# Two layers of cross-attention, each followed by a routed expert network

A Trainium2 kernel in raw Bass, and a series of changes to it. Each change is traced through the code, then its result is given.

The kernel runs two layers over 2048 tokens; each has an attention phase (`attention0`, `attention1`) followed by `experts`. Every phase is a set of per-engine programs inside `nc.Block()`, and counting semaphores such as `s["enc_tp"]` or `s["hid_t_ready"]` order each producer against its consumer and each reader against the next overwrite. In `experts` a first block normalises the tokens, computes gate logits and builds routing tables, and a later block runs `NB` = 39 blocks of 128 routed rows through three lanes of `xg`, `rows` and `y`. The pool gathers rows and scatters results with accumulating DMAs, the tensor engine transposes and multiplies, the scalar engine applies the activation function, and the vector engine evicts PSUM and scales by the gate. Loops count their waits from the block number, often with a semaphore seeded by `sem_inc` so that the first trips pass.

## The inputs

The reference program's inputs, by name, type and shape:

~~~text
x: float32 [4, 512, 256]
ctx_1024: float32 [4, 1024, 256]
mask_BxSxS2_bf1: bool [4, 512, 1024]
L0_xattn_w_sim: float32 [768]
L0_xattn_b_sim: float32 [1]
L0_xattn_W_qv: float32 [1024, 256]
L0_xattn_b_qv: float32 [256]
L0_ffn_gate_w: float32 [12, 256]
L0_ffn_expert_bias: float32 [12]
L0_ffn_w1: float32 [8, 512, 256]
L0_ffn_w2: float32 [8, 256, 512]
L1_xattn_Wq: float32 [256, 256]
L1_xattn_Wkv: float32 [256, 512]
L1_xattn_Wo: float32 [256, 256]
L1_ffn_Wg: float32 [256, 8]
L1_ffn_alpha: float32 [8]
L1_ffn_ln_w: float32 [8, 256]
L1_ffn_ln_b: float32 [8, 256]
L1_ffn_fc1_w: float32 [8, 256, 1024]
L1_ffn_fc1_b: float32 [8, 1024]
L1_ffn_fc2_w: float32 [8, 1024, 256]
L1_ffn_fc2_b: float32 [8, 256]
~~~

## The kernel

This version passes the check below. Parts that the changes do not touch are left out, as marked.

~~~python
from contextlib import ExitStack
import numpy as np
import concourse.bass as bass
from concourse import mybir
F32 = mybir.dt.float32
BF16 = mybir.dt.bfloat16
I32 = mybir.dt.int32
U8 = mybir.dt.uint8
ALU = mybir.AluOpType
ACT = mybir.ActivationFunctionType
AX = mybir.AxisListType
ds = bass.ds
P = 128
B, S, D = 4, 512, 256
M = 1024
T = B * S // P
TB = S // P
KD = D // P
JC = M // P
H, HD = 4, 64
E = 8
NB = (2 * T * P - E) // P + E
NBX = NB + 1
EPS = 1e-5
BIG = 3e38
LANES = 3
C_IDENT = 0
C_ONES = C_IDENT + P
C_BEFORE = C_ONES + P
C_ROW = C_BEFORE + P
C_TOKEN = C_ROW + P
C_PAD = C_TOKEN + T
C_ZERO = C_PAD + 1
C_EPS = C_ZERO + 1
C_THR = C_EPS + 1
C_BLK = C_THR + T
C_EXP = C_BLK + NBX
C_END = C_EXP + 12 * T
# ... lines 39 to 41 left out
    c[:, C_IDENT:C_IDENT + P] = np.eye(P)
    c[:, C_ONES:C_ONES + P] = 1
    c[:, C_BEFORE:C_BEFORE + P] = p[:, None] < p[None, :]
    c[:, C_ROW:C_ROW + P] = p[None, :]
    c[:, C_TOKEN:C_TOKEN + T] = p[:, None] + P * np.arange(T)[None, :] + 1
    c[:, C_PAD] = T * P + p + 1
    c[:, C_EPS] = EPS
    c[:, C_THR:C_THR + T] = P * np.arange(T)
    c[:, C_BLK:C_BLK + NBX] = np.arange(NBX)
    c[:, C_EXP:C_END] = np.repeat(np.arange(12), T)[None, :]
    return c
def apart(m, eng):
    eng.sem_inc(m.s_apart[eng is m.nc.vector], 1)
class Mem:
    pass
def load_phase(nc, m, dram):
    s_in = m.s_const
    with nc.Block() as block:
        @block.sync
        def _(sp):
            sp.dma_start(m.x[:], dram["x"].rearrange("(t p) d -> p t d", p=P)).then_inc(s_in, 16)
            sp.dma_start(m.const[:], dram["const"]).then_inc(s_in, 16)
            sp.wait_ge(s_in, 32)
def layer_norm_stats(nc, m, tag):
    s_st = m.sem(f"{tag}_bn_done")
    s_v = m.sem(f"{tag}_stat_step")
    s_sq = m.sem(f"{tag}_sqrt_done")
    with nc.Block() as block:
        @block.vector
        def _(dve):
            with dve.Fori(0, T) as g:
                nc.vector.bn_stats(m.bn[:, ds(g, 1), :].rearrange("p a s -> p (a s)"),
                                   m.x[:, ds(g, 1), :].rearrange("p a d -> p (a d)")).then_inc(s_st, 1)
            dve.wait_ge(s_st, T)
            mean_e, m2_e, mean_o, m2_o = (m.bn[:, :, k] for k in (1, 2, 4, 5))
            nc.vector.tensor_tensor(m.mean2[:], mean_e, mean_o, ALU.add).then_inc(s_v, 1)
            nc.vector.tensor_tensor(m.diff[:], mean_e, mean_o, ALU.subtract).then_inc(s_v, 1)
            nc.vector.tensor_tensor(m.m2[:], m2_e, m2_o, ALU.add).then_inc(s_v, 1)
            dve.wait_ge(s_v, 3)
            nc.vector.tensor_scalar(m.mean[:], m.mean2[:], 0.5, None, ALU.mult).then_inc(s_v, 1)
            nc.vector.scalar_tensor_tensor(m.dd[:], m.diff[:], 0.25, m.diff[:], ALU.mult, ALU.mult).then_inc(s_v, 1)
            dve.wait_ge(s_v, 5)
            nc.vector.scalar_tensor_tensor(m.var[:], m.m2[:], 1.0 / D, m.dd[:], ALU.mult, ALU.add).then_inc(s_v, 1)
            dve.wait_ge(s_sq, 1)
            nc.vector.reciprocal(m.rstd[:], m.std[:]).then_inc(s_v, 1)
        @block.scalar
        def _(act):
            act.wait_ge(s_v, 6)
            nc.scalar.activation(m.std[:], m.var[:], ACT.Sqrt, bias=m.const[:, C_EPS:C_EPS + 1]).then_inc(s_sq, 1)
def normalise(nc, m, out, g):
    return nc.vector.tensor_scalar(out, m.x[:, ds(g, 1), :].rearrange("p a d -> p (a d)"),
                                   m.mean[:, ds(g, 1)], m.rstd[:, ds(g, 1)], ALU.subtract, ALU.mult)
def attention0(nc, m, dram):
    with ExitStack() as ctx:
        sb = lambda n, s, d=F32: ctx.enter_context(nc.sbuf_tensor("a_" + n, s, d))
        ps = lambda n, s: ctx.enter_context(nc.psum_tensor("a_" + n, s, F32))
        enc = [sb(f"enc{q}", [P, TB, D]) for q in range(2)]
        enc_t = [sb(f"enc_t{q}", [P, KD, S]) for q in range(2)]
        u_t = [sb(f"u_t{q}", [P, KD, S]) for q in range(2)]
        ctx_t = [sb(f"ctx_t{q}", [P, KD, M]) for q in range(2)]
        ctx_n = [sb(f"ctx_n{q}", [P, JC, D]) for q in range(2)]
        prob = [sb(f"prob{q}", [P, M]) for q in range(2)]
        prob_t = sb("prob_t", [P, JC, S])
        hq_t = sb("hq_t", [P, KD, S])
        prod_t = sb("prod_t", [P, KD, S])
        wqv = sb("wqv", [P, 4 * KD, D])
        wenc = sb("wenc", [P, KD, D])
# ... lines 109 to 117 left out
        ngmax = sb("ngmax", [P, 1])
        bexp = sb("bexp", [P, TB])
        bsum = sb("bsum", [P, 1])
        binv = sb("binv", [P, 1])
        hc = sb("hc", [P, KD])
        upd = sb("upd", [P, TB, D])
        sc = [ps(f"sc{q}", [P, M]) for q in range(2)]
        tp = [ps(f"tp{q}", [P, S]) for q in range(2)]
        av = [ps(f"av{q}", [P, S]) for q in range(2)]
        small, proj = sc[0], sc[1]
        ident = m.const[:, C_IDENT:C_IDENT + P]
        ones = m.const[:, C_ONES:C_ONES + P]
        names = ("w_in enc_ready enc_tp enc_t_ready u_t_ready ctx_free qk_done max_done "
                 "exp_done inv_done prob_ready tp_lo tp_hi ev_lo ev_hi av_done hq_a hq_d prod_ready a_done "
                 "mtot_ready mrow_ready mrow_tp ngmax1_ready ngmax_bc ngmax_ready bexp_ready hc_done "
                 "binv_ready hc_ready wenc_ready proj_done upd_half upd_ready x_ready").split()
        s = {n: m.sem("a_" + n) for n in names}
        ctx_t_in = [m.sem(f"a_ctx_t_in{q}") for q in range(2)]
        ctx_n_in = [m.sem(f"a_ctx_n_in{q}") for q in range(2)]
        with nc.Block() as block:
            @block.sync
            def _(sp):
                sp.dma_start(wsim[:], dram["w_sim"]).then_inc(s["w_in"], 16)
                sp.dma_start(bsim[:], dram["b_sim"].partition_broadcast(P)).then_inc(s["w_in"], 16)
                sp.dma_start(wqv[:], dram["W_qv"].rearrange("(c p) d -> p c d", p=P)).then_inc(s["w_in"], 16)
                sp.dma_start(bqv[:], dram["b_qv"].partition_broadcast(P)).then_inc(s["w_in"], 16)
                for b in range(B):
                    if b >= 2:
                        sp.wait_ge(s["av_done"], KD * (b - 1))
                    sp.dma_start(ctx_t[b % 2][:], dram["ctx_t"][:, b * M:(b + 1) * M]
                                 .rearrange("(k p) j -> p k j", p=P)).then_inc(ctx_t_in[b % 2], 16)
                    sp.dma_start(ctx_n[b % 2][:], dram["ctx"][b * M:(b + 1) * M, :]
                                 .rearrange("(j p) d -> p j d", p=P)).then_inc(ctx_n_in[b % 2], 16)
                for e in range(E):
                    sp.dma_start(m.w1_0[:, e, :, :], dram["w1_0"][e].rearrange("(k p) f -> p k f", p=P)).then_inc(m.s_w0, 16)
                    sp.dma_start(m.w2_0[:, e, :, :], dram["w2_0"][e].rearrange("(c p) d -> p c d", p=P)).then_inc(m.s_w0, 16)
            @block.tensor
            def _(pe):
                pe.wait_ge(s["w_in"], 64)
                with pe.Fori(0, B // 2) as pair:
                    for q in range(2):
                        b, g0 = pair * 2 + q, pair * (2 * TB) + q * TB
                        pe.wait_ge(s["enc_ready"], g0 + TB)
                        pe.wait_ge(s["hq_a"], b + 1)
                        pe.wait_ge(s["hq_d"], b + 1)
                        for k in range(KD):
                            for t in range(TB):
                                mm = nc.tensor.transpose(av[k][:, t * P:(t + 1) * P],
                                                         enc[q][:, t, k * P:(k + 1) * P], ident)
                            mm.then_inc(s["enc_tp"], 1)
                        pe.wait_ge(ctx_t_in[q], pair * 16 + 16)
                        pe.wait_ge(s["u_t_ready"], b * KD + KD)
                        pe.wait_ge(s["enc_t_ready"], b * KD + KD)
                        def scores(t):
                            pe.wait_ge(s["exp_done"], g0 + t + 1)
                            if t == 1:
                                pe.wait_ge(s["upd_ready"], b + 1)
                            for half in range(2):
                                for k in range(KD):
                                    mm = nc.tensor.matmul(sc[t % 2][:, half * 512:(half + 1) * 512],
                                                          u_t[q][:, k, t * P:(t + 1) * P],
                                                          ctx_t[q][:, k, half * 512:(half + 1) * 512],
                                                          start=(k == 0), stop=(k == KD - 1))
                            mm.then_inc(s["qk_done"], 1)
                        def turn(t):
                            pe.wait_ge(s["prob_ready"], g0 + t + 1)
# ... lines 184 to 205 left out
                        nc.tensor.transpose(small[0:1, 8:8 + P], mrow[:], ident).then_inc(s["mrow_tp"], 1)
                        pe.wait_ge(ctx_n_in[q], pair * 16 + 16)
                        pe.wait_ge(s["ev_lo"], g0 + TB + 1)
                        pe.wait_ge(s["ev_hi"], g0 + TB + 2)
# ... lines 210 to 238 left out
            def _(act):
                act.sem_inc(s["exp_done"], 2)
                act.sem_inc(s["ev_lo"], 1)
                act.sem_inc(s["hq_a"], 1)
                with act.Fori(0, B // 2) as pair:
                    for q in range(2):
                        b, g0 = pair * 2 + q, pair * (2 * TB) + q * TB
                        for k in range(KD):
                            act.wait_ge(s["enc_tp"], b * KD + k + 1)
                            nc.scalar.activation(enc_t[q][:, k, :], av[k][:], ACT.Copy).then_inc(s["enc_t_ready"], 1)
                        for t in range(TB):
                            g = g0 + t
                            act.wait_ge(s["max_done"], g + 1)
                            act.wait_ge(s["ev_hi"], g + 1)
                            nc.scalar.activation(prob[t % 2][:], sc[t % 2][:], ACT.Exp, bias=nmax[:, ds(g, 1)],
                                                 accum_out=rsum[:, ds(g, 1)]).then_inc(s["exp_done"], 1)
                            if t:
                                act.wait_ge(s["tp_lo"], g)
                                nc.scalar.activation(prob_t[:, 0:JC // 2, (t - 1) * P:t * P],
                                                     tp[0][:].rearrange("p (j i) -> p j i", i=P),
                                                     ACT.Copy).then_inc(s["ev_lo"], 1)
                        act.wait_ge(s["tp_lo"], g0 + TB)
                        nc.scalar.activation(prob_t[:, 0:JC // 2, (TB - 1) * P:TB * P],
                                             tp[0][:].rearrange("p (j i) -> p j i", i=P), ACT.Copy).then_inc(s["ev_lo"], 1)
                        act.wait_ge(s["ngmax_ready"], b + 1)
                        nc.scalar.activation(bexp[:], mtot[:], ACT.Exp, bias=ngmax[:],
                                             accum_out=bsum[:]).then_inc(s["bexp_ready"], 1)
                        act.wait_ge(s["av_done"], b * KD + 1)
                        nc.scalar.activation(hq_t[:, 0, :], av[0][:], ACT.Copy).then_inc(s["hq_a"], 1)
            @block.vector
            def _(dve):
                dve.sem_inc(s["ev_hi"], 2)
                dve.sem_inc(s["hq_d"], 1)
                dve.sem_inc(s["upd_ready"], 1)
                dve.sem_inc(s["x_ready"], 1)
                dve.wait_ge(s["w_in"], 64)
                with dve.Fori(0, B // 2) as pair:
                    for q in range(2):
                        b, g0 = pair * 2 + q, pair * (2 * TB) + q * TB
                        for t in range(TB):
                            normalise(nc, m, enc[q][:, t, :], g0 + t).then_inc(s["enc_ready"], 1)
                        for k in range(KD):
                            dve.wait_ge(s["enc_t_ready"], b * KD + k + 1)
                            nc.vector.tensor_scalar(u_t[q][:, k, :], enc_t[q][:, k, :], wsim[:, 2 * KD + k:2 * KD + k + 1],
                                                    wsim[:, KD + k:KD + k + 1], ALU.mult, ALU.add).then_inc(s["u_t_ready"], 1)
                        def maximum(t):
                            dve.wait_ge(s["qk_done"], g0 + t + 1)
                            nc.vector.tensor_reduce(nmax[:, ds(g0 + t, 1)], sc[t % 2][:], AX.X, ALU.max,
                                                    negate=True).then_inc(s["max_done"], 1)
                        def scale(t):
                            dve.wait_ge(s["exp_done"], g0 + t + 3)
                            nc.vector.reciprocal(rinv[:, ds(g0 + t, 1)], rsum[:, ds(g0 + t, 1)]).then_inc(s["inv_done"], 1)
                            dve.wait_ge(s["inv_done"], g0 + t + 1)
                            nc.vector.tensor_scalar(prob[t % 2][:], prob[t % 2][:], rinv[:, ds(g0 + t, 1)], None,
                                                    ALU.mult).then_inc(s["prob_ready"], 1)
                        def evict(t):
                            dve.wait_ge(s["tp_hi"], g0 + t + 1)
                            nc.vector.tensor_copy(prob_t[:, JC // 2:JC, t * P:(t + 1) * P],
                                                  tp[1][:].rearrange("p (j i) -> p j i", i=P)).then_inc(s["ev_hi"], 1)
# ... lines 298 to 304 left out
                        dve.wait_ge(s["a_done"], b + 1)
                        dve.wait_ge(s["max_done"], g0 + TB)
                        nc.vector.scalar_tensor_tensor(mtot[:], small[:, 0:TB], bsim[:, 0:1], nmax[:, ds(g0, TB)],
                                                       ALU.add, ALU.subtract).then_inc(s["mtot_ready"], 1)
# ... lines 309 to 316 left out
                        dve.wait_ge(s["av_done"], b * KD + 2)
                        nc.vector.tensor_copy(hq_t[:, 1, :], av[1][:]).then_inc(s["hq_d"], 1)
                        dve.wait_ge(s["hc_done"], b + 1)
                        nc.vector.reciprocal(binv[:], small[:, 137:138]).then_inc(s["binv_ready"], 1)
# ... lines 321 to 342 left out
            @block.gpsimd
            def _(pool):
                with pool.Fori(0, B // 2) as pair:
                    for q in range(2):
                        b = pair * 2 + q
                        pool.wait_ge(s["hq_a"], b + 2)
                        pool.wait_ge(s["hq_d"], b + 2)
                        nc.gpsimd.tensor_tensor(prod_t[:], enc_t[q][:], hq_t[:], ALU.mult).then_inc(s["prod_ready"], 1)
def attention1(nc, m, dram):
    with ExitStack() as ctx:
        sb = lambda n, s, d=F32: ctx.enter_context(nc.sbuf_tensor("c_" + n, s, d))
        ps = lambda n, s: ctx.enter_context(nc.psum_tensor("c_" + n, s, F32))
# ... lines 355 to 369 left out
        UB = H * TB
# ... lines 371 to 385 left out
        with nc.Block() as block:
            @block.sync
            def _(sp):
                sp.dma_start(wq[:], dram["Wq"].rearrange("(k p) d -> p k d", p=P)).then_inc(s["w_in"], 16)
                sp.dma_start(wkv[:], dram["Wkv"].rearrange("(k p) d -> p k d", p=P)).then_inc(s["w_in"], 16)
                sp.dma_start(wo[:], dram["Wo"].rearrange("(k p) d -> p k d", p=P)).then_inc(s["w_in"], 16)
                for b in range(B):
                    if b >= 2:
                        sp.wait_ge(s["v_d"], b - 1)
                        sp.wait_ge(s["v_a"], b - 1)
                        sp.wait_ge(s["mfin_ready"], b - 1)
                    sp.dma_start(ctx_t[b % 2][:], dram["ctx_t"][:, b * M:(b + 1) * M]
                                 .rearrange("(k p) j -> p k j", p=P)).then_inc(ctx_t_in[b % 2], 16)
                    sp.dma_start(mask[b % 2][:], dram["mask"][b * S:(b + 1) * S, :]
                                 .rearrange("(t p) j -> p t j", p=P)).then_inc(mask_in[b % 2], 16)
                for e in range(E):
                    sp.dma_start(m.w2_1[:, e, :, :], dram["w2_1"][e].rearrange("(c p) d -> p c d", p=P)).then_inc(m.s_w2, 16)
            @block.gpsimd
            def _(pool):
                pool.sem_inc(s["minf_ready"], 1)
                with pool.Fori(0, B // 2) as pair:
                    for q in range(2):
                        b = pair * 2 + q
                        pool.wait_ge(mask_in[q], pair * 16 + 16)
                        pool.wait_ge(s["minf_ready"], b + 1)
                        apart(m, pool)
                        nc.gpsimd.tensor_scalar(mfin[:], mask[q][:], -1.0, BIG, ALU.add, ALU.mult).then_inc(s["mfin_ready"], 1)
                        pool.wait_ge(s["mfin_ready"], b + 1)
                        pool.wait_ge(s["att_ready"], b * KD + KD)
                        apart(m, pool)
                        nc.gpsimd.tensor_scalar(minf[:], mfin[:], 10.0, 1.0, ALU.mult, ALU.mult).then_inc(s["minf_ready"], 1)
# ... lines 417 to 505 left out
            def _(act):
                act.sem_inc(s["exp_done"], 2)
                act.sem_inc(s["ev_lo"], 1)
                act.sem_inc(s["att_ready"], 2)
                with act.Fori(0, B // 2) as pair:
                    for q in range(2):
                        b = pair * 2 + q
                        u0 = pair * (2 * UB) + q * UB
                        act.wait_ge(s["xn_tp"], b * KD + 1)
                        nc.scalar.activation(xn_t[:, 0, :], av[0][:], ACT.Copy).then_inc(s["xn_ev_a"], 1)
                        act.wait_ge(s["kv_done"], b * 4 + 1)
                        nc.scalar.activation(k_t[:, 0, :], sc[0][:], ACT.Copy).then_inc(s["k_ready"], 1)
                        for c in range(KD):
                            act.wait_ge(s["q_done"], b * KD + c + 1)
                            nc.scalar.activation(q_t[:, c, :], av[c][:], ACT.Copy,
                                                 scale=float(HD) ** -0.5).then_inc(s["q_ready"], 1)
                        act.wait_ge(s["kv_done"], b * 4 + 3)
                        nc.scalar.activation(v[:, 0:JC // 2, :], sc[0][:].rearrange("p (j d) -> p j d", d=D),
                                             ACT.Copy).then_inc(s["v_a"], 1)
                        for u in range(UB + 1):
                            if u < UB:
                                act.wait_ge(s["nmax_ready"], u0 + u + 1)
                                nc.scalar.activation(prob[u % 2][:], prob[u % 2][:], ACT.Exp, bias=nmax[:, u % 2:u % 2 + 1],
                                                     accum_out=rsum[:, u % 2:u % 2 + 1]).then_inc(s["exp_done"], 1)
                            if u:
                                t = (u - 1) % TB
                                act.wait_ge(s["tp_lo"], u0 + u)
                                nc.scalar.activation(prob_t[:, 0:JC // 2, t * P:(t + 1) * P],
                                                     tp[0][:].rearrange("p (j i) -> p j i", i=P), ACT.Copy).then_inc(s["ev_lo"], 1)
                            if u == UB // 2 + 2:
                                act.wait_ge(s["av_done"], b * H + 2)
                                nc.scalar.activation(att_t[:, 0, :], av[0][:], ACT.Copy).then_inc(s["att_ready"], 1)
                        act.wait_ge(s["av_done"], b * H + 4)
                        nc.scalar.activation(att_t[:, 1, :], av[1][:], ACT.Copy).then_inc(s["att_ready"], 1)
            @block.vector
            def _(dve):
                dve.sem_inc(s["ev_hi"], 2)
                dve.sem_inc(s["x_ready"], 2)
                with dve.Fori(0, B // 2) as pair:
                    for q in range(2):
# ... lines 546 to 549 left out
                        dve.wait_ge(s["xn_tp"], b * KD + 2)
                        nc.vector.tensor_copy(xn_t[:, 1, :], av[1][:]).then_inc(s["xn_ev_d"], 1)
                        dve.wait_ge(s["kv_done"], b * 4 + 2)
                        nc.vector.tensor_copy(k_t[:, 1, :], sc[1][:]).then_inc(s["k_ready"], 1)
# ... lines 554 to 556 left out
                        def maximum(u):
                            t, w = u % TB, u % 2
                            dve.wait_ge(s["qk_done"], u0 + u + 1)
                            dve.wait_ge(s["ev_hi"], u0 + u + 1)
                            apart(m, dve)
                            nc.vector.tensor_tensor_reduce(out=prob[w][:], in0=sc[w][:], in1=minf[:, t, :], scale=1.0,
                                                           scalar=-BIG, op0=ALU.add, op1=ALU.max,
                                                           accum_out=max_[:, w:w + 1]).then_inc(s["max_done"], 1)
                            dve.wait_ge(s["max_done"], u0 + u + 1)
                            nc.vector.tensor_scalar(nmax[:, w:w + 1], max_[:, w:w + 1], -1.0, None, ALU.mult).then_inc(s["nmax_ready"], 1)
                        def scale(u):
# ... lines 568 to 572 left out
                        def evict(u):
                            t = u % TB
                            dve.wait_ge(s["tp_hi"], u0 + u + 1)
                            nc.vector.tensor_copy(prob_t[:, JC // 2:JC, t * P:(t + 1) * P],
                                                  tp[1][:].rearrange("p (j i) -> p j i", i=P)).then_inc(s["ev_hi"], 1)
# ... lines 578 to 590 left out
def experts(nc, m, dram, layer):
    first = layer == 0
    ne = 12 if first else E
    F = 512 if first else 1024
    FC = F // P
    w1, w2 = (m.w1_0, m.w2_0) if first else (m.w1_1, m.w2_1)
    tag = "b_" if first else "d_"
    with ExitStack() as ctx:
        sb = lambda n, s, d=F32: ctx.enter_context(nc.sbuf_tensor(tag + n, s, d))
        ps = lambda n, s: ctx.enter_context(nc.psum_tensor(tag + n, s, F32))
# ... lines 601 to 612 left out
        sr = lambda n, s, d=F32: scratch.enter_context(nc.sbuf_tensor(tag + n, s, d))
# ... lines 614 to 653 left out
        scratch.close()
        xg = [sb(f"xg{q}", [P, D]) for q in range(LANES)]
        rows = [sb(f"rows{q}", [P, 1], I32) for q in range(LANES)]
        y = [sb(f"y{q}", [P, D]) for q in range(LANES)]
        yb = sb("yb", [P, D])
        xg_t = sb("xg_t", [P, KD, P])
        hid = sb("hid", [P, F])
        hid_t = sb("hid_t", [P, FC, P])
        tpx = [ps(f"tpx{q}", [P, 512]) for q in range(2)]
        hps = ps("hps", [P, 1024])
        hps_t = [ps(f"hps_t{q}", [P, 512]) for q in range(2)]
        yps = ps("yps", [P, 512])
        lps = [yps, ps("mps", [P, 512])]
        names = ("w_in xn_ready xn_tp xn_t_ready logit_done logit_ready xn_kept step tot_ready exp_ready "
                 "lane_ready val_ready lane_used map_done route_ready xn_out "
                 "bias_in rows_ready xg_tp xg_t_ready up_done hid_ready hid_tp_lo hid_tp_hi "
                 "hid_t_ready down_done yb_ready y_ready added out_done").split()
        s = {n: m.sem(tag + n) for n in names}
        gathered = [m.sem(f"{tag}gathered{q}") for q in range(LANES)]
        with nc.Block() as block:
            @block.sync
            def _(sp):
                sp.dma_start(gw[:], dram["gate_0" if first else "gate_1"].rearrange("(k p) e -> p k e", p=P)).then_inc(s["w_in"], 16)
                if first:
                    sp.dma_start(ebias[:], dram["ebias"].partition_broadcast(P)).then_inc(s["w_in"], 16)
                else:
                    sp.dma_start(alpha[:], dram["alpha"].partition_broadcast(P)).then_inc(s["w_in"], 16)
                    sp.dma_start(b1[:], dram["b1"]).then_inc(s["bias_in"], 16)
                    sp.dma_start(b2[:], dram["b2"].partition_broadcast(P)).then_inc(s["bias_in"], 16)
                    sp.dma_start(ln_w[:], dram["ln_w"]).then_inc(s["bias_in"], 16)
                    sp.dma_start(ln_b[:], dram["ln_b"]).then_inc(s["bias_in"], 16)
                    for e in range(E):
                        sp.dma_start(w1[:, e, :, :], dram["w1_1"][e].rearrange("(k p) f -> p k f", p=P)).then_inc(m.s_w1, 16)
                sp.wait_ge(s["xn_kept"], T + 2)
                sp.dma_start(dram["rows"][0:T * P, :].rearrange("(t p) d -> p t d", p=P), xn_all[:]).then_inc(s["xn_out"], 16)
                sp.dma_start(dram["rows"][T * P:(T + 1) * P, :], xn_all[:, 0, :]).then_inc(s["xn_out"], 16)
                if first:
                    sp.wait_ge(s["route_ready"], 1)
                sp.dma_start(dram["acc"][0:T * P, :].rearrange("(t p) d -> p t d", p=P), m.x[:]).then_inc(s["xn_out"], 16)
                sp.dma_start(dram["acc"][T * P:(T + 1) * P, :], m.x[:, 0, :]).then_inc(s["xn_out"], 16)
                sp.wait_ge(s["xn_out"], 64)
            @block.tensor
            def _(pe):
                pe.wait_ge(s["w_in"], 32)
                with pe.Fori(0, T // 2) as i:
                    for q in range(2):
                        t = i * 2 + q
                        pe.wait_ge(s["xn_ready"], t + 1)
                        for k in range(KD):
                            mm = nc.tensor.transpose(tpx[q][:, k * P:(k + 1) * P], xn[q][:, k * P:(k + 1) * P], ident)
                        mm.then_inc(s["xn_tp"], 1)
                        pe.wait_ge(s["xn_t_ready"], t + 1)
                        pe.wait_ge(s["logit_ready"], t + 1)
                        for k in range(KD):
                            mm = nc.tensor.matmul(lps[q][:, 0:ne], xn_t[q][:, k, :], gw[:, k, :], start=(k == 0), stop=(k == KD - 1))
                        mm.then_inc(s["logit_done"], 1)
                pe.wait_ge(s["lane_ready"], 1)
                nc.tensor.matmul(yps[:, 0:E * T], before, load[:].rearrange("p e t -> p (e t)"), start=True, stop=True)
                nc.tensor.matmul(yps[:, E * T:2 * E * T], ones, load[:].rearrange("p e t -> p (e t)"),
                                 start=True, stop=True).then_inc(s["tot_ready"], 1)
                for k in range(2):
                    pe.wait_ge(s["lane_ready"], k + 2)
                    pe.wait_ge(s["val_ready"], k + 1)
                    for t in range(T):
                        mm = nc.tensor.matmul(hps[:, 0:2 * NBX], in_lane[:, t, :], val[k][:, t, :, :].rearrange("p a b -> p (a b)"),
                                              start=(k == 0 and t == 0), stop=(k == 1 and t == T - 1))
                    mm.then_inc(s["lane_used"], 1)
            @block.scalar
            def _(act):
                act.sem_inc(s["xn_kept"], 2)
                with act.Fori(0, T // 2) as i:
                    for q in range(2):
                        t = i * 2 + q
                        act.wait_ge(s["xn_tp"], t + 1)
                        nc.scalar.activation(xn_t[q][:], tpx[q][:, 0:D].rearrange("p (k t) -> p k t", k=KD),
                                             ACT.Copy).then_inc(s["xn_t_ready"], 1)
                        nc.scalar.activation(xn_all[:, ds(t, 1), :].rearrange("p a d -> p (a d)"), xn[q][:],
                                             ACT.Copy).then_inc(s["xn_kept"], 1)
                act.wait_ge(s["exp_ready"], 1)
                nc.scalar.activation(e2[:], dlog[:], ACT.Exp).then_inc(s["exp_ready"], 1)
            @block.vector
            def _(dve):
                dve.sem_inc(s["logit_ready"], 2)
                dve.wait_ge(s["w_in"], 32)
                with dve.Fori(0, T // 2) as i:
                    for q in range(2):
                        t = i * 2 + q
                        dve.wait_ge(s["xn_kept"], t + 1)
                        normalise(nc, m, xn[q][:], t).then_inc(s["xn_ready"], 1)
                    for q in range(2):
                        t = i * 2 + q
                        dve.wait_ge(s["logit_done"], t + 1)
                        out = logit[:, :, ds(t, 1)].rearrange("p e a -> p (e a)")
                        if first:
                            nc.vector.tensor_tensor(out, lps[q][:, 0:ne], ebias[:], ALU.add).then_inc(s["logit_ready"], 1)
                        else:
                            nc.vector.tensor_copy(out, lps[q][:, 0:ne]).then_inc(s["logit_ready"], 1)
                steps = [0]
                def after(ins):
                    steps[0] += 1
                    ins.then_inc(s["step"], 1)
                    dve.wait_ge(s["step"], steps[0])
                dve.wait_ge(s["logit_ready"], T + 2)
                V = nc.vector
                expert_no = m.const[:, C_EXP:C_EXP + ne * T].rearrange("p (e t) -> p e t", t=T)
                over_e = lambda a: a.rearrange("p e t -> p t e")
                by_e = lambda a, n=ne: a.unsqueeze(1).broadcast_to([P, n, T])
                by_t = lambda a: a.unsqueeze(2).broadcast_to([P, E, T])
                src = logit
# ... lines 763 to 843 left out
        with nc.Block() as block:
            @block.sync
            def _(sp):
                sp.wait_ge(s["added"], 16 * NB)
                src = dram["acc"][0:T * P, :]
                if first:
                    sp.dma_start(m.x[:], src.rearrange("(t p) d -> p t d", p=P)).then_inc(s["out_done"], 16)
                else:
                    sp.dma_start(dram["out"], src).then_inc(s["out_done"], 16)
                sp.wait_ge(s["out_done"], 16)
            @block.gpsimd
            def _(pool):
                def gather(n, q):
                    nc.gpsimd.tensor_copy(rows[q][:], row_slot[:, ds(n, 1)]).then_inc(s["rows_ready"], 1)
                    pool.wait_ge(s["rows_ready"], n + 1)
                    apart(m, pool)
                    nc.gpsimd.indirect_dma_start(out=xg[q][:], out_offset=None, in_=dram["rows"],
                                                 in_offset=bass.IndirectOffsetOnAxis(ap=rows[q][:], axis=0)).then_inc(gathered[q], 16)
                def add(n, q):
                    pool.wait_ge(s["y_ready"], n + 2)
                    apart(m, pool)
                    nc.gpsimd.indirect_dma_start(out=dram["acc"], out_offset=bass.IndirectOffsetOnAxis(ap=rows[q][:], axis=0),
                                                 in_=y[q][:], in_offset=None, compute_op=ALU.add).then_inc(s["added"], 16)
                    pool.wait_ge(s["added"], n * 16 + 16)
                for q in range(LANES):
                    gather(q, q)
                with pool.Fori(0, NB // LANES - 1) as i:
                    for q in range(LANES):
                        n = i * LANES + q
                        add(n, q)
                        gather(n + LANES, q)
                for q in range(LANES):
                    add(NB - LANES + q, q)
            @block.tensor
            def _(pe):
                if first:
                    pe.wait_ge(m.s_w0, 16 * 2 * E)
                else:
                    pe.wait_ge(m.s_w1, 16 * E)
                    pe.wait_ge(m.s_w2, 16 * E)
                def expert(n):
                    return pe.value_load(expert_of[0:1, ds(n, 1)], min_val=0, max_val=E - 1)
                def turn_in(n, q, turn):
                    pe.wait_ge(gathered[q], turn * 16 + 16)
                    pe.wait_ge(s["xg_t_ready"], n + 1)
                    for k in range(KD):
                        mm = nc.tensor.transpose(tpx[0][:, k * P:(k + 1) * P], xg[q][:, k * P:(k + 1) * P], ident)
                    mm.then_inc(s["xg_tp"], 1)
                def up(n):
                    e = expert(n)
                    pe.wait_ge(s["xg_t_ready"], n + 2)
                    pe.wait_ge(s["hid_ready"], n + 1)
                    for c in range(F // 512):
                        for k in range(KD):
                            mm = nc.tensor.matmul(hps[:, c * 512:(c + 1) * 512], xg_t[:, k, :],
                                                  w1[:, ds(e, 1), k, c * 512:(c + 1) * 512].rearrange("p a f -> p (a f)"),
                                                  start=(k == 0), stop=(k == KD - 1))
                    mm.then_inc(s["up_done"], 1)
                def turn_hidden(n):
                    pe.wait_ge(s["hid_ready"], n + 2)
                    for half, done in enumerate(("hid_tp_lo", "hid_tp_hi")):
                        pe.wait_ge(s["hid_t_ready"], n * 2 + half + 1)
                        for c in range(FC // 2):
                            at = half * (FC // 2) + c
                            mm = nc.tensor.transpose(hps_t[half][:, c * P:(c + 1) * P], hid[:, at * P:(at + 1) * P], ident)
                        mm.then_inc(s[done], 1)
                def down(n):
                    e = expert(n)
                    pe.wait_ge(s["yb_ready" if not first else "y_ready"], n + 1)
                    for c in range(FC):
                        if c % (FC // 2) == 0:
                            pe.wait_ge(s["hid_t_ready"], n * 2 + c // (FC // 2) + 3)
                        mm = nc.tensor.matmul(yps[:, 0:D], hid_t[:, c, :], w2[:, ds(e, 1), c, :].rearrange("p a d -> p (a d)"),
                                              start=(c == 0), stop=(c == FC - 1))
                    mm.then_inc(s["down_done"], 1)
                turn_in(0, 0, 0)
                up(0)
                turn_in(1, 1, 0)
                with pe.Fori(0, NB // LANES - 1) as i:
                    for q in range(LANES):
                        n = i * LANES + q
                        up(n + 1)
                        turn_in(n + 2, (q + 2) % LANES, i + (q + 2) // LANES)
                        turn_hidden(n)
                        down(n)
                for q in range(LANES):
                    n = NB - LANES + q
                    if q + 1 < LANES:
                        up(n + 1)
                    if q + 2 < LANES:
                        turn_in(n + 2, q + 2, NB // LANES - 1)
                    turn_hidden(n)
                    down(n)
            @block.scalar
            def _(act):
                act.sem_inc(s["hid_t_ready"], 2)
                if not first:
                    act.wait_ge(s["bias_in"], 64)
                with act.Fori(0, NB) as n:
                    if not first:
                        e = act.value_load(expert_of[0:1, ds(n, 1)], min_val=0, max_val=E - 1)
                    for half in range(2):
                        src = hps_t[half][:, 0:F // 2].rearrange("p (c t) -> p c t", t=P)
                        c0 = half * (FC // 2)
                        if half == 0:
                            act.wait_ge(s["hid_tp_lo"], n + 1)
                        else:
                            act.wait_ge(s["hid_tp_hi"], n + 2)
                        if first:
                            op = nc.scalar.activation(hid_t[:, c0:c0 + FC // 2, :], src, ACT.Silu)
                        else:
                            for c in range(FC // 2):
                                op = nc.scalar.activation(hid_t[:, c0 + c, :], src[:, c, :], ACT.Gelu_apprx_tanh,
                                                          bias=b1[:, ds(e, 1), c0 + c])
                        op.then_inc(s["hid_t_ready"], 1)
            @block.vector
            def _(dve):
# ... lines 961 to 964 left out
                def expert(n):
                    return None if first else dve.value_load(expert_of[0:1, ds(n, 1)], min_val=0, max_val=E - 1)
                def take_in(n):
                    e = expert(n)
                    dve.wait_ge(s["xg_tp"], n + 1)
                    if first:
                        nc.vector.tensor_copy(xg_t[:], tpx[0][:, 0:D].rearrange("p (k t) -> p k t", k=KD)).then_inc(s["xg_t_ready"], 1)
# ... lines 972 to 975 left out
                        op.then_inc(s["xg_t_ready"], 1)
                def take_hidden(n):
                    dve.wait_ge(s["up_done"], n + 1)
                    dve.wait_ge(s["hid_tp_hi"], n + 1)
                    nc.vector.tensor_copy(hid[:], hps[:, 0:F]).then_inc(s["hid_ready"], 1)
                def result(n, q):
                    e = expert(n)
                    dve.wait_ge(s["down_done"], n + 1)
                    gate = gate_slot[:, ds(n, 1)]
                    if first:
                        nc.vector.tensor_scalar(y[q][:], yps[:, 0:D], gate, None, ALU.mult).then_inc(s["y_ready"], 1)
                    else:
                        dve.wait_ge(s["y_ready"], n + 1)
                        nc.vector.tensor_tensor(yb[:], yps[:, 0:D], b2[:, ds(e, 1), :].rearrange("p a d -> p (a d)"),
                                                ALU.add).then_inc(s["yb_ready"], 1)
                        dve.wait_ge(s["yb_ready"], n + 2)
                        nc.vector.tensor_scalar(y[q][:], yb[:], gate, None, ALU.mult).then_inc(s["y_ready"], 1)
                take_in(0)
                take_hidden(0)
                take_in(1)
                with dve.Fori(0, NB // LANES - 1) as i:
                    for q in range(LANES):
                        n = i * LANES + q
                        take_in(n + 2)
                        take_hidden(n + 1)
# ... lines 1001 to 1008 left out
def build(nc, dram):
    m = Mem()
    with ExitStack() as top:
        m.sem = lambda name: top.enter_context(nc.semaphore(name))
        sb = lambda n, s, d=F32: top.enter_context(nc.sbuf_tensor(n, s, d))
# ... lines 1014 to 1025 left out
        with ExitStack() as weights:
            m.w1_0 = weights.enter_context(nc.sbuf_tensor("w1_0", [P, E, KD, 512], F32))
            m.w2_0 = weights.enter_context(nc.sbuf_tensor("w2_0", [P, E, 4, D], F32))
# ... lines 1029 to 1032 left out
        with ExitStack() as weights:
            m.w2_1 = weights.enter_context(nc.sbuf_tensor("w2_1", [P, E, 8, D], F32))
# ... lines 1035 to 1037 left out
            m.w1_1 = weights.enter_context(nc.sbuf_tensor("w1_1", [P, E, KD, 1024], F32))
            experts(nc, m, dram, 1)
def kernel(x, ctx_1024, mask_BxSxS2_bf1, L0_xattn_w_sim, L0_xattn_b_sim, L0_xattn_W_qv, L0_xattn_b_qv,
# ... lines 1041 to 1073 left out
    dram = {n: nc.dram_tensor(f"in_{n}", a.shape, mybir.dt.from_np(a.dtype), kind="ExternalInput").ap()
            for n, a in host.items()}
    dram["rows"] = nc.dram_tensor("rows", [(T + 1) * P, D], F32, kind="Internal").ap()
    dram["acc"] = nc.dram_tensor("acc", [(T + 1) * P, D], F32, kind="Internal").ap()
    dram["out"] = nc.dram_tensor("out_x", [B * S, D], F32, kind="ExternalOutput").ap()
# ... lines 1079 to 1082 left out
~~~

## The check

Each version is built for the chip and then run in the instruction-level simulator with its race detector on. The run must end, and the outputs must be finite and agree with the reference within bounds. A version can fail by a data race (a PSUM bank conflict among them), a semaphore race, a deadlock, NaN or inf, wrong values, a read of memory that it has not written, or a refusal by the build. The simulator fills memory that was never written with NaN and refuses most reads of bytes that still belong to an earlier tile.

## Change 1, to the kernel above

~~~diff
--- before.py
+++ after.py
@@ -985,7 +985,6 @@
                     if first:
                         nc.vector.tensor_scalar(y[q][:], yps[:, 0:D], gate, None, ALU.mult).then_inc(s["y_ready"], 1)
                     else:
-                        dve.wait_ge(s["y_ready"], n + 1)
                         nc.vector.tensor_tensor(yb[:], yps[:, 0:D], b2[:, ds(e, 1), :].rearrange("p a d -> p (a d)"),
                                                 ALU.add).then_inc(s["yb_ready"], 1)
                         dve.wait_ge(s["yb_ready"], n + 2)
~~~

In the non-first layer's `result`, the vector engine no longer waits for `y_ready` to reach `n + 1` before it writes `yb`. Two things are to be checked: whether the previous block's read of `yb` is ordered before this block's `tensor_tensor` overwrites it, and whether the `yb_ready` wait at `n + 2` still orders the write of `yb` before the read that fills `y[q]`.

`result(n)` writes `yb` with `tensor_tensor`, then reads it with the `tensor_scalar` that raises `y_ready`. `NB` is 39, so take blocks 36 and 37 of the tail. In `result` block 37's write now waits only for `down_done` at 38. `down(37)` waits for `yb_ready` at 38, which block 36's `tensor_tensor` raises before `yb` is read. The pool's `add(36, 0)` does wait for that read, but it raises only `added` and, through `apart`, `m.s_apart`, and no printed vector or tensor wait is on either; in the loop a `gather` follows each `add` and feeds `turn_in`, while the tail has adds alone.

What is left is the order of the vector queue. By the Trainium skill's VectorE page an instruction that is not held can start before earlier ones finish, and these operands all start at partition 0, so nothing holds it. Block 37's write of `yb` is unordered against block 36's read, a race. The `yb_ready` wait still works: `down(n)` needs `n + 1`, and `n + 2` is this block's own increment.

Verdict: it fails with a data race.

Result: the version failed with a data race.

~~~text
RaceCondition: Single-core race (core 0)
WRITE(d_yb) without proper synchronization with prior op READ(d_yb) which is DVE instruction #1174, but this WRITE is only synchronized with DVE instructions through #1173.
Prior Instruction I-5694 : DVE TensorScalarPtr wait:S[d_yb_ready]>=38 out=[dt.float32@d_y0_set:[[256, 128], [1, 256]]] in=[dt.float32@d_yb_set:[[256, 128], [1, 256]], dt.float32@d_gate_slot_set+36:[[40, 128], [1, 1]]] op0=AluOpType.mult reverse0=False op1=AluOpType.bypass reverse1=False apply_transpose=False is_tensor_scalar_addr=False is_scalar_tensor_tensor=False is_tensor_tensor_scan=False negate_second_output=False  update:S[d_y_ready]++1
[cut]
~~~

## Change 2, to the kernel above

~~~diff
--- before.py
+++ after.py
@@ -278,8 +278,8 @@
                         for t in range(TB):
                             normalise(nc, m, enc[q][:, t, :], g0 + t).then_inc(s["enc_ready"], 1)
                         for k in range(KD):
-                            dve.wait_ge(s["enc_t_ready"], b * KD + k + 1)
-                            nc.vector.tensor_scalar(u_t[q][:, k, :], enc_t[q][:, k, :], wsim[:, 2 * KD + k:2 * KD + k + 1],
+                            dve.wait_ge(s["enc_tp"], b * KD + k + 1)
+                            nc.vector.tensor_scalar(u_t[q][:, k, :], av[k][:], wsim[:, 2 * KD + k:2 * KD + k + 1],
                                                     wsim[:, KD + k:KD + k + 1], ALU.mult, ALU.add).then_inc(s["u_t_ready"], 1)
                         def maximum(t):
                             dve.wait_ge(s["qk_done"], g0 + t + 1)
~~~

In `attention0`, the vector engine computes `u_t[q]` directly from `av[k]` after waiting on `enc_tp`, instead of from `enc_t[q]` after waiting on `enc_t_ready`. Two things are to be checked: whether the scalar and vector engines are kept from accessing one bank of `av[k]` at the same time, and whether `av[k]` is not rewritten until the vector engine has read it.

`av[k]` is `[P, S]` in fp32, 512 columns or 2048 bytes: one whole bank on all 128 partitions. The tensor engine's transposes raise `enc_tp` to `b * KD + k + 1`. On that count the scalar engine copies `av[k]` into `enc_t[q]`. The vector engine now waits for the same count of the same semaphore and reads `av[k]` for `u_t[q]`. For `b` = 0 and `k` = 0, `enc_tp` at 1 releases both reads at once. The copy raises `enc_t_ready` and the vector engine raises `u_t_ready`, but neither of these two instructions waits for the other's semaphore. The Trainium skill's PSUM page counts a scalar read beside a vector read in one bank and quadrant as a collision that returns wrong data, so the two reads conflict.

The rewrite is guarded. After the transposes the tensor engine waits for both `u_t_ready` and `enc_t_ready` at `b * KD + KD`, so both reads are over before any later write of `av[k]`.

Verdict: it fails with a data race.

Result: the version failed with a data race.

~~~text
PsumBankConflict: PSUM bank conflict (core 0): Activation READ(a_av0) and the earlier DVE READ(a_av0) both use PSUM bank 6, partitions 0-31, and nothing orders them: the earlier instruction is DVE instruction #28 and engine Activation is only synchronized with DVE instructions through #27. Two engines may not access one 2048-byte PSUM bank within the same 32-partition quadrant at the same time, reads included and whether or not their bytes overlap (here partitions 0-127 on DVE and 0-127 on Activation): the bank is one single-ported RAM per partition and the hardware does not arbitrate. On trn2 the NEFF runs to completion and NRT reports TRAINIUM_NC_ERROR_TYPE_PSUM_COLLISION (NRT_EXEC_COMPLETED_WITH_ERR, code 1004), a colliding read can return corrupted data and a colliding Activation or DVE write is mostly dropped; measured for every pairing of a PE write, an Activation read or write and a DVE read or write in one block, clean across quadrants and across banks. Order the two with a semaphore wait, or put them on different banks. (neuron-cc's scheduler fences such pairs, in a pass concourse does not run; Tile serializes the accesses to each PSUM bank.)
[cut]
~~~

## Change 3, to the kernel above

~~~diff
--- before.py
+++ after.py
@@ -663,7 +663,7 @@
         hps = ps("hps", [P, 1024])
         hps_t = [ps(f"hps_t{q}", [P, 512]) for q in range(2)]
         yps = ps("yps", [P, 512])
-        lps = [yps, ps("mps", [P, 512])]
+        mps = ps("mps", [P, 512])
         names = ("w_in xn_ready xn_tp xn_t_ready logit_done logit_ready xn_kept step tot_ready exp_ready "
                  "lane_ready val_ready lane_used map_done route_ready xn_out "
                  "bias_in rows_ready xg_tp xg_t_ready up_done hid_ready hid_tp_lo hid_tp_hi "
@@ -705,7 +705,7 @@
                         pe.wait_ge(s["xn_t_ready"], t + 1)
                         pe.wait_ge(s["logit_ready"], t + 1)
                         for k in range(KD):
-                            mm = nc.tensor.matmul(lps[q][:, 0:ne], xn_t[q][:, k, :], gw[:, k, :], start=(k == 0), stop=(k == KD - 1))
+                            mm = nc.tensor.matmul(mps[:, q * 16:q * 16 + ne], xn_t[q][:, k, :], gw[:, k, :], start=(k == 0), stop=(k == KD - 1))
                         mm.then_inc(s["logit_done"], 1)
                 pe.wait_ge(s["lane_ready"], 1)
                 nc.tensor.matmul(yps[:, 0:E * T], before, load[:].rearrange("p e t -> p (e t)"), start=True, stop=True)
@@ -745,9 +745,9 @@
                         dve.wait_ge(s["logit_done"], t + 1)
                         out = logit[:, :, ds(t, 1)].rearrange("p e a -> p (e a)")
                         if first:
-                            nc.vector.tensor_tensor(out, lps[q][:, 0:ne], ebias[:], ALU.add).then_inc(s["logit_ready"], 1)
+                            nc.vector.tensor_tensor(out, mps[:, q * 16:q * 16 + ne], ebias[:], ALU.add).then_inc(s["logit_ready"], 1)
                         else:
-                            nc.vector.tensor_copy(out, lps[q][:, 0:ne]).then_inc(s["logit_ready"], 1)
+                            nc.vector.tensor_copy(out, mps[:, q * 16:q * 16 + ne]).then_inc(s["logit_ready"], 1)
                 steps = [0]
                 def after(ins):
                     steps[0] += 1
@@ -985,7 +985,6 @@
                     if first:
                         nc.vector.tensor_scalar(y[q][:], yps[:, 0:D], gate, None, ALU.mult).then_inc(s["y_ready"], 1)
                     else:
-                        dve.wait_ge(s["y_ready"], n + 1)
                         nc.vector.tensor_tensor(yb[:], yps[:, 0:D], b2[:, ds(e, 1), :].rearrange("p a d -> p (a d)"),
                                                 ALU.add).then_inc(s["yb_ready"], 1)
                         dve.wait_ge(s["yb_ready"], n + 2)
~~~

The gate logits of both `q` now go to column ranges of the single tile `mps` instead of the two tiles in `lps`, and `result` drops its `y_ready` wait before writing `yb`. Two things are to be checked: whether tensor writes and vector reads of `mps` never meet in its bank, and whether the previous read of `yb` is ordered before its next overwrite.

`mps` is `[P, 512]` in fp32, 2048 bytes, so it is one bank; columns from `q * 16` keep the two tiles apart in bytes only. The vector engine reads tile `t` and raises `logit_ready`, which starts at 2. The tensor engine waits for `t + 1` before writing tile `t`: the seed of 2 and `t - 1` reads, that is tiles 0 to `t - 2`. The read of tile `t - 1` is not among them. For `t` = 1 the seed alone meets the wait. `logit_done` at 1 releases the read of tile 0, and `xn_ready` and `xn_t_ready` concern the inputs, so the write may meet that read. The Trainium skill's PSUM page calls this a collision even with disjoint columns.

`yb` is a second fault. In the second layer `down(n)` waits for `yb_ready`, raised before the earlier `tensor_scalar` reads `yb`, and not for `y_ready`, so in the tail the next `tensor_tensor` is unordered against that read. It lies in a later block of `experts` than the gate loop, so the bank conflict is met first.

Verdict: it fails with a data race.

Result: the version failed with a data race.

~~~text
PsumBankConflict: PSUM bank conflict (core 0): PE WRITE(b_mps) and the earlier DVE READ(b_mps) both use PSUM bank 7, partitions 0-31, and nothing orders them: the earlier instruction is DVE instruction #189 and engine PE is only synchronized with DVE instructions through #188. Two engines may not access one 2048-byte PSUM bank within the same 32-partition quadrant at the same time, reads included and whether or not their bytes overlap (here partitions 0-127 on DVE and 0-127 on PE): the bank is one single-ported RAM per partition and the hardware does not arbitrate. On trn2 the NEFF runs to completion and NRT reports TRAINIUM_NC_ERROR_TYPE_PSUM_COLLISION (NRT_EXEC_COMPLETED_WITH_ERR, code 1004), a colliding read can return corrupted data and a colliding Activation or DVE write is mostly dropped; measured for every pairing of a PE write, an Activation read or write and a DVE read or write in one block, clean across quadrants and across banks. Order the two with a semaphore wait, or put them on different banks. (neuron-cc's scheduler fences such pairs, in a pass concourse does not run; Tile serializes the accesses to each PSUM bank.)
[cut]
~~~
